# A change to a kernel

A Trainium2 kernel in raw Bass. Each change is traced through the code before it is run; then its result is given, and at the end why.

## The inputs

The reference program's inputs, by name, type and shape:

~~~text
x: float32 [128, 128, 384]
adj: bool [128, 128, 128]
L0_gnn_Wq: float32 [384, 384]
L0_gnn_bq: float32 [384]
L0_gnn_Wk: float32 [384, 384]
L0_gnn_bk: float32 [384]
L0_gnn_Wv: float32 [384, 384]
L0_gnn_bv: float32 [384]
L0_gnn_Wf: float32 [384, 384]
L0_gnn_bf: float32 [384]
L1_gnn_Wq: float32 [384, 384]
L1_gnn_bq: float32 [384]
L1_gnn_Wk: float32 [384, 384]
L1_gnn_bk: float32 [384]
L1_gnn_Wv: float32 [384, 384]
L1_gnn_bv: float32 [384]
L1_gnn_Wf: float32 [384, 384]
L1_gnn_bf: float32 [384]
~~~

## The kernel

This version passes the check below. Parts that the changes do not touch are left out, as marked.

~~~python
from contextlib import ExitStack
import numpy as np
import concourse.bass as bass
from concourse import mybir
F32 = mybir.dt.float32
F16 = mybir.dt.float16
U8 = mybir.dt.uint8
I32 = mybir.dt.int32
ALU = mybir.AluOpType
ACT = mybir.ActivationFunctionType
AX_X = mybir.AxisListType.X
P = 128
EPS = 1e-5
NEG = 9000000000000000.0
LAYERS = 2
def build(nc, x, adj, layers, out):
    GRAPHS, NODES, H = x.shape
    HEADS = 6
    DH = H // HEADS
    KT = H // P
    PER = 4
    TOK = PER * NODES
    GROUPS = GRAPHS // PER
    VW = DH + 2
    PAIRS = HEADS // 2
    assert NODES == P and GROUPS % 2 == 0
    HS = 4.0
    PROJ_TOP = 2.0 ** 12
    OUT_TOP = 2.0 ** 8
    LEAST = 2.0 ** -20
    FIRST, LAST = -3, LAYERS * GROUPS
    AHEAD = 4
    LOOP_AT = 6
    X_BUFFERS = 7
    BODY = 2 * X_BUFFERS
    ROUNDS = (LAST - AHEAD - 3 - LOOP_AT) // BODY
    CONSTS = 11
    JOBS = PER + 2 * KT
    SQ = 32
    QUADS = P // SQ
    RUN = KT * SQ
    PIECES = (((0, 1), (2, 3, 4)), ((5, 6), (7, 8)), ((9, 10), (11, 12, 13)), ((14, 15), (16, 17)))
    JOBS_ENDED = []
# ... lines 44 to 48 left out
    PROJ_BANKS = 3
    def exists(t):
        return 0 <= t <= LAST - 1
    def unit_no(t):
        return min(t, LAST)
    def layer_of(t):
        return 0 if t < AHEAD else 1 if t >= LAST - AHEAD else (t - AHEAD + 1) % 2
    def group_of(t):
        if t < AHEAD:
            return t
        if t >= LAST - AHEAD:
            return t - LAST + GROUPS
        return (t - AHEAD) // 2 if layer_of(t) else (t + AHEAD - 1) // 2
    def first_layer_slot(group):
        return group if group < AHEAD else 2 * group - AHEAD + 1
    def chunks_done(i, part):
        return [p // KT for p in PIECES[i][part] if p % KT == KT - 1]
    def unit_count(t, m, each=1, plus=0):
        return each * unit_no(t) + plus + (m * (each * BODY) if m is not None else 0)
    def group_count(t, m, each=1, plus=0):
        return each * group_of(t) + plus + (m * (each * BODY // 2) if m is not None else 0)
    def adj_count(t, m):
        return 16 * (unit_no(t) // 2 + 1) + (m * (16 * BODY // 2) if m is not None else 0)
    def x_count(group, m):
        return 16 * (group // X_BUFFERS + 1) + (m * 16 if m is not None else 0)
    def ended(kind, n):
        return JOBS_ENDED.index((kind, n))
    def bank_of(kind, n):
        return 0 if kind == "v" else 1 + n % 2
    def held_before(t, kind, n):
        if kind == "v":
            return (t, ended("v", n - 1)) if n else (t - 1, ended("v", PER - 1))
        return (t, ended("qk", n - 2)) if n >= 2 else (t - 1, ended("qk", n - 2 + 2 * KT))
    def wait(eng, sem, value):
        if isinstance(value, int) and value <= 0:
            return
        eng.wait_ge(sem, value)
    def wait_apart(eng, count, sem, value):
        if isinstance(value, int):
            wait(eng, sem, value)
            return
        eng.reg_mov(count, value)
        eng.wait_ge(consts_set, CONSTS)
        eng.wait_ge(sem, count)
    def graph_at(t, i, steps):
        return t + (i + steps) // PER, (i + steps) % PER
    def over_slots(eng, slot):
        for t in range(FIRST + 2, LOOP_AT):
            slot(t, None)
        with eng.Fori(0, ROUNDS) as m:
            for t in range(LOOP_AT, LOOP_AT + BODY):
                slot(t, m)
        for t in range(LOOP_AT + BODY * ROUNDS, LAST + 2):
            slot(t, None)
    with ExitStack() as ctx:
        def sb(name, shape, dt):
            return ctx.enter_context(nc.sbuf_tensor(name, shape, dt))
        def bank(name):
            return ctx.enter_context(nc.psum_tensor(name, [P, 512], F32))
        def sem(name):
            return ctx.enter_context(nc.semaphore(name))
        NAMES = ("q", "k", "v", "f")
        w_raw = [[sb(f"w{n}_raw{l}", [P, KT, H], F32) for n in NAMES] for l in range(LAYERS)]
        w_hi = [[sb(f"w{n}_hi{l}", [P, KT, H], F16) for n in NAMES] for l in range(LAYERS)]
# ... lines 113 to 117 left out
        ones = sb("ones", [P, P], F32)
        ident = sb("ident", [P, P], F32)
        minus_half = sb("minus_half", [P, 1], F32)
        largest = sb("largest", [P, 6], F32)
        largest_all = sb("largest_all", [P, 6], F32)
        bound = sb("bound", [P, 4], F32)
        power = sb("power", [P, 4], F32)
        inverse = sb("inverse", [P, 4], F32)
        w_scale = [sb(f"w_scale{l}", [P, 4], F32) for l in range(LAYERS)]
        b_scale = sb("b_scale", [P, 2], F32)
        both = sb("both", [P, 2], F32)
        exp_scale = [sb(f"exp_scale{l}", [P, 1], F32) for l in range(LAYERS)]
        out_scale = [sb(f"out_scale{l}", [P, 1], F32) for l in range(LAYERS)]
# ... lines 131 to 142 left out
        h_blocks = [sb(f"h_blocks{k}", [P, QUADS, RUN], F32) for k in range(2)]
        h_moved = [sb(f"h_moved{k}", [P, QUADS, RUN], F32) for k in range(2)]
# ... lines 145 to 148 left out
        h_dram = nc.dram_tensor("h_dram", (PER, QUADS, SQ, QUADS, RUN), F32, kind="Internal").ap()
        c_dram = nc.dram_tensor("c_dram", (PER, QUADS, SQ, QUADS, RUN), F32, kind="Internal").ap()
# ... lines 151 to 162 left out
        ct_hi = [sb(f"ct_hi{k}", [P, KT, NODES], F16) for k in range(2)]
        ct_lo = [sb(f"ct_lo{k}", [P, KT, NODES], F16) for k in range(2)]
        ps_scores = [bank("ps_scores0"), bank("ps_scores1")]
        ps_pt = [bank("ps_pt0"), bank("ps_pt1")]
        ps_out = bank("ps_out")
        ps_proj = [bank(f"ps_proj{k}") for k in range(PROJ_BANKS)]
        CAST_ORDER = (2, 0, 1, 3)
        x_loaded = [sem(f"x_loaded{b}") for b in range(X_BUFFERS)]
        adj_loaded = [sem("adj_loaded0"), sem("adj_loaded1")]
        w_loaded = [[sem(f"w{n}_loaded{l}") for n in NAMES] for l in range(LAYERS)]
        b_loaded = [sem("b_loaded0"), sem("b_loaded1")]
        f_loaded = sem("f_loaded")
        consts_set = sem("consts_set")
        ident_set = sem("ident_set")
        setup_chain = sem("setup_chain")
        largest_found = sem("largest_found")
        largest_shared = sem("largest_shared")
        scales_set = sem("scales_set")
        w_hi_set = sem("w_hi_set")
        weights_set = sem("weights_set")
        v_bias_spread = sem("v_bias_spread")
        out_bias_summed = sem("out_bias_summed")
# ... lines 185 to 193 left out
        h_blocked = sem("h_blocked")
        h_kept = [sem(f"h_kept{i}") for i in range(PER)]
        h_back = [sem(f"h_back{i}") for i in range(PER)]
        ht_hi_set = sem("ht_hi_set")
        ht_set = sem("ht_set")
# ... lines 199 to 207 left out
        pt_set = sem("pt_set")
# ... lines 209 to 217 left out
        out_added = sem("out_added")
        stored = [sem(f"stored{i}") for i in range(PER)]
        def x_of(t):
            return x_tile[group_of(t) % X_BUFFERS]
        def moved_in_order(tile):
            return tile[:, :, :].rearrange("p a (c k) -> p c a k", c=KT)
        def in_order(view):
            return view.rearrange("p c (a k) -> p c a k", a=QUADS)
        def head_of(s):
            return 2 * (s % PAIRS) + s // PAIRS
        block = ctx.enter_context(nc.Block())
        @block.sync
        def _(sp):
            count = sp.alloc_register("count")
            def load_x(t, m):
                first = sp.snap(group_count(t, m, PER)) if m is not None else group_count(t, m, PER)
                g = group_of(t)
                if g >= X_BUFFERS:
                    for i in range(PER):
                        wait_apart(sp, count, stored[i], group_count(t, m, 16, 16 * (1 - X_BUFFERS)))
                sp.dma_start(x_of(t)[:, :, :], x[bass.ds(first, PER), :, :].rearrange("b n d -> n b d")
                             ).then_inc(x_loaded[g % X_BUFFERS], 16)
            def load_adj(t, m):
                first = sp.snap(group_count(t, m, PER)) if m is not None else group_count(t, m, PER)
                if unit_no(t) >= 2:
                    wait_apart(sp, count, mask_set, unit_count(t, m, 1, -1))
                sp.dma_start(adj_u8[unit_no(t) % 2][:, :, :],
                             adj[bass.ds(first, PER), :, :].rearrange("b q k -> q b k")
                             ).then_inc(adj_loaded[unit_no(t) % 2], 16)
            def load_weights(l):
                wts = layers[l]
                with nc.allow_non_contiguous_dma(reason="3 x 384 bias values, once a layer"):
                    for j, b in enumerate(("bq", "bk")):
                        sp.dma_start(qk_bias_raw[l][:, j, :], wts[b].rearrange("(c p) -> p c", p=P)).then_inc(b_loaded[l], 16)
                    sp.dma_start(v_bias_raw[l][:, :], wts["bv"].rearrange("(c p) -> p c", p=P)).then_inc(b_loaded[l], 16)
                for j, w in enumerate(("Wq", "Wk", "Wv", "Wf")):
                    sp.dma_start(w_raw[l][j][:, :, :], wts[w].rearrange("(c p) n -> p c n", p=P)).then_inc(w_loaded[l][j], 16)
            def load_out_bias(l):
                wait(sp, out_bias_summed, l)
                sp.dma_start(f_bias_raw[:, :], layers[l]["bf"].rearrange("(a n) -> a n", a=1)).then_inc(f_loaded, 16)
            def keep_blocks(t, i, blocked, blocks, dram, kept, back, m):
                wait_apart(sp, count, back[i], unit_count(t, m, 16 * QUADS))
                wait_apart(sp, count, blocked, unit_count(t, m, PER, i + 1))
                sp.dma_start(dram[i, :, :, :, :].rearrange("a r b n -> (a r) b n"), blocks[i % 2][:, :, :]
                             ).then_inc(kept[i], 16)
            def bring_back(t, i, dram, moved, kept, back, taken, m):
                wait_apart(sp, count, taken, unit_count(t, m, PER, i - 1))
                wait_apart(sp, count, kept[i], unit_count(t, m, 16, 16))
                for quad in range(QUADS):
                    sp.dma_start(moved[i % 2][quad * SQ:(quad + 1) * SQ, :, :],
                                 dram[i, :, :, quad, :].rearrange("a r n -> r a n")).then_inc(back[i], 16)
# ... lines 269 to 275 left out
            def slot(t, m):
                for i in range(PER):
                    cu, ci = graph_at(t, i, -3)
                    hu, hi = graph_at(t, i, 9)
                    su, si = graph_at(t, i, -5)
                    if exists(cu):
                        keep_blocks(cu, ci, c_blocked, c_blocks, c_dram, c_kept, c_back, m)
                    if exists(hu):
                        keep_blocks(hu, hi, h_blocked, h_blocks, h_dram, h_kept, h_back, m)
                    if exists(su) and layer_of(su) == 1:
                        store(su, si, m)
                    if i == 0 and exists(t + 2):
                        load_adj(t + 2, m)
                    if (t, i) == (-1, 0):
                        load_out_bias(1)
                    if i == 3 and exists(t + 4) and layer_of(t + 4) == 0 and group_of(t + 4) >= X_BUFFERS:
                        load_x(t + 4, m)
                    if exists(cu):
                        bring_back(cu, ci, c_dram, c_moved, c_kept, c_back, ct_set, m)
                    if exists(hu):
                        bring_back(hu, hi, h_dram, h_moved, h_kept, h_back, ht_set, m)
            load_x(0, None)
            load_out_bias(0)
            load_weights(0)
            load_x(1, None)
            slot(FIRST, None)
            slot(FIRST + 1, None)
            for group in range(2, X_BUFFERS):
                load_x(first_layer_slot(group), None)
            load_weights(1)
            over_slots(sp, slot)
            for i in range(PER):
                sp.wait_ge(stored[i], 16 * GROUPS)
        @block.gpsimd
        def _(pool):
            count = pool.alloc_register("count")
            def setup(l):
                pool.wait_ge(largest_found, 5 * (l + 1))
                nc.gpsimd.partition_all_reduce(largest_all[:, :], largest[:, :], P,
                                               bass.bass_isa.ReduceOp.max).then_inc(largest_shared, 1)
            def norm(t, i, m):
                done = unit_count(t, m, PER, i + 1)
                wait_apart(pool, count, h_ready, unit_count(t, m, PER, i - 1))
                wait_apart(pool, count, mean_found, done)
                nc.gpsimd.tensor_scalar(var_eps[i % 2][:, :], mean_var[i % 2][:, 1:2], EPS, HS ** -2, ALU.add,
                                        ALU.mult).then_inc(var_ready, 1)
                pool.wait_ge(var_ready, done)
                nc.gpsimd.tensor_tensor(rstd[i % 2][:, :], var_eps[i % 2][:, :], minus_half[:, :], ALU.pow).then_inc(rstd_ready, 1)
                wait_apart(pool, count, rstd_ready, done)
                nc.gpsimd.tensor_scalar(shift[i % 2][:, :], mean_var[i % 2][:, 0:1], rstd[i % 2][:, :], -1.0, ALU.mult,
                                        ALU.mult).then_inc(norm_ready, 1)
# ... lines 327 to 333 left out
            def ctx_lo(t, i, m):
                pool.wait_ge(ct_hi_set, unit_count(t, m, PER, i + 1))
                nc.gpsimd.tensor_tensor(in_order(ct_lo[i % 2][:, :, :]), moved_in_order(c_moved[i % 2]),
                                        in_order(ct_hi[i % 2][:, :, :]), ALU.subtract).then_inc(ct_set, 1)
# ... lines 338 to 342 left out
            def h_lo(t, i, m):
                b, rows = unit_no(t) % 2, slice(i * NODES, (i + 1) * NODES)
                pool.wait_ge(ht_hi_set, unit_count(t, m, PER, i + 1))
                nc.gpsimd.tensor_tensor(in_order(ht_lo[b][:, :, rows]), moved_in_order(h_moved[i % 2]),
                                        in_order(ht_hi[b][:, :, rows]), ALU.subtract).then_inc(ht_set, 1)
            def slot(t, m):
                for i in range(PER):
                    nu, ni = graph_at(t, i, 10)
                    hu, hi = graph_at(t, i, 8)
                    cu, ci = graph_at(t, i, -4)
                    if (t, i) == (FIRST + 1, 2):
                        setup(0)
                    if (t, i) == (0, 1):
                        setup(1)
                    if exists(nu):
                        norm(nu, ni, m)
                    if exists(t + 1):
                        add_out_bias(t + 1, i, m)
                    if exists(cu):
                        ctx_lo(cu, ci, m)
                    if exists(t):
                        subtract_max(t, i, m)
                    if exists(hu):
                        h_lo(hu, hi, m)
            nc.gpsimd.memset(minus_half[:, :], -0.5).then_inc(consts_set, 1)
            nc.gpsimd.memset(ones[:, :], 1.0).then_inc(consts_set, 1)
            nc.gpsimd.memset(ident[:, :], 0.0).then_inc(consts_set, 1)
            for b in range(2):
                for vs, one in ((v_hi, 1.0), (v_lo, 0.0)):
                    nc.gpsimd.memset(vs[b][:, :, :, DH:DH + 1], one).then_inc(consts_set, 1)
                    nc.gpsimd.memset(vs[b][:, :, :, DH + 1:VW], 0.0).then_inc(consts_set, 1)
            pool.wait_ge(consts_set, CONSTS)
            nc.gpsimd.affine_select(out=ident[:, :], in_=ident[:, :], compare_op=ALU.not_equal, fill=1.0,
                                    base=0, pattern=[[-1, P]], channel_multiplier=1).then_inc(ident_set, 1)
            slot(FIRST, None)
            slot(FIRST + 1, None)
            over_slots(pool, slot)
        @block.tensor
        def _(pe):
            def setup(l):
                pe.wait_ge(v_bias_spread, l + 1)
                pe.wait_ge(w_loaded[l][3], 16)
                pe.wait_ge(f_loaded, 16 * (l + 1))
                acc = ps_pt[l][:, 0:H]
                for c in range(KT):
                    pe.matmul(acc, v_bias_wide[:, c, :], w_raw[l][3][:, c, :], start=(c == 0), stop=False)
                pe.matmul(acc, ones[0:1, :], f_bias_raw[0:1, :], start=False, stop=True).then_inc(out_bias_summed, 1)
            def three(acc, a_hi, a_lo, b_hi, b_lo, first=True, last=True):
                pe.matmul(acc, a_hi, b_hi, start=first, stop=False)
                pe.matmul(acc, a_hi, b_lo, start=False, stop=False)
                return pe.matmul(acc, a_lo, b_hi, start=False, stop=last)
            def free_bank(t, kind, n, m):
                held, place = held_before(t, kind, n)
                wait(pe, proj_set, unit_count(held, m, JOBS, place + 1))
            def project_v(t, i, m):
                b, l = unit_no(t) % 2, layer_of(t)
                pe.wait_ge(ht_set, unit_count(t, m, PER, i + 1))
                if unit_no(t) <= AHEAD and i == 0:
                    pe.wait_ge(weights_set, 4 * l + 1)
                free_bank(t, "v", i, m)
                acc = ps_proj[bank_of("v", i)][:, 0:H]
                rows = slice(i * NODES, (i + 1) * NODES)
                for c in range(KT):
                    mm = three(acc, ht_hi[b][:, c, rows], ht_lo[b][:, c, rows], w_hi[l][2][:, c, :],
                               w_lo[l][2][:, c, :], c == 0, c == KT - 1)
                mm.then_inc(projected, 1)
            def project_qk(t, piece, m):
                b, l = unit_no(t) % 2, layer_of(t)
                chunk, c = piece // KT, piece % KT
                if piece == 0:
                    pe.wait_ge(ht_set, unit_count(t, m, PER, PER))
                    if unit_no(t) <= AHEAD:
                        pe.wait_ge(weights_set, 4 * (l + 1))
                if c == 0:
                    free_bank(t, "qk", chunk, m)
                which, cols = chunk // KT, slice((chunk % KT) * P, (chunk % KT + 1) * P)
                mm = three(ps_proj[bank_of("qk", chunk)][:, :], w_hi[l][which][:, c, cols],
                           w_lo[l][which][:, c, cols], ht_hi[b][:, c, :], ht_lo[b][:, c, :], c == 0, c == KT - 1)
                if c == KT - 1:
                    mm.then_inc(projected, 1)
            def turn_probs(t, i, m):
                if (t, i) == (0, 0):
                    pe.wait_ge(out_bias_set, LAYERS)
                wait(pe, pt_set, unit_count(t, m, 2 * PER, 2 * i))
                pe.wait_ge(exp_done, unit_count(t, m, PER, i + 1))
                for s in range(HEADS):
                    mm = pe.transpose(ps_pt[s // PAIRS][:, (s % PAIRS) * P:(s % PAIRS + 1) * P],
                                      probs[i % 2][:, s, :], ident[:, :])
                    if s % PAIRS == PAIRS - 1:
                        mm.then_inc(pt_turned, 1)
            def apply_probs(t, i, m):
                b = unit_no(t) % 2
                ou, oi = graph_at(t, i, -3)
                if exists(ou):
                    pe.wait_ge(out_added, unit_count(ou, m, PER, oi + 1))
                else:
                    wait(pe, ctx_ready, unit_count(t, m, PER, i))
                pe.wait_ge(pt_set, unit_count(t, m, 2 * PER, 2 * i + 2))
                for s in range(HEADS):
                    hd = head_of(s)
                    mm = three(ps_out[:, hd * VW:(hd + 1) * VW], pt_hi[i % 2][:, s, :], pt_lo[i % 2][:, s, :],
                               v_hi[b][:, i, hd, :], v_lo[b][:, i, hd, :])
                mm.then_inc(ctx_summed, 1)
            def score(t, i, m):
                b = unit_no(t) % 2
# ... lines 448 to 451 left out
                for c in range(PAIRS):
                    for q, k, first, last in ((qk_hi, qk_hi, True, False), (qk_hi, qk_lo, False, False),
                                              (qk_lo, qk_hi, False, True)):
                        for odd in range(2):
                            rows = slice(odd * DH, (odd + 1) * DH)
                            mm = pe.matmul(ps_scores[odd][:, c * P:(c + 1) * P], q[b][rows, c, cols],
                                           k[b][rows, KT + c, cols], start=first, stop=last)
                mm.then_inc(scored, 1)
            def output(t, i, m):
                l = layer_of(t)
                cu, ci = graph_at(t, i, 2)
                if exists(cu):
                    pe.wait_ge(ctx_ready, unit_count(cu, m, PER, ci + 1))
                else:
                    pe.wait_ge(out_added, unit_count(t, m, PER, i))
                pe.wait_ge(ct_set, unit_count(t, m, PER, i + 1))
                for c in range(KT):
                    mm = three(ps_out[:, 0:H], ct_hi[i % 2][:, c, :], ct_lo[i % 2][:, c, :], w_hi[l][3][:, c, :],
                               w_lo[l][3][:, c, :], c == 0, c == KT - 1)
                mm.then_inc(out_summed, 1)
            def slot(t, m):
                for i in range(PER):
                    tu, ti = graph_at(t, i, -1)
                    pu, pi = graph_at(t, i, -2)
                    ou, oi = graph_at(t, i, -4)
                    if exists(t + 1):
                        project_v(t + 1, i, m)
                    if exists(t):
                        score(t, i, m)
                    if exists(tu):
                        turn_probs(tu, ti, m)
                    if exists(pu):
                        apply_probs(pu, pi, m)
                    if (t, i) == (-1, 2):
                        setup(1)
                    if exists(t + 1):
                        for piece in PIECES[i][0] + PIECES[i][1]:
                            project_qk(t + 1, piece, m)
                    if exists(ou):
                        output(ou, oi, m)
            pe.wait_ge(ident_set, 1)
            slot(FIRST, None)
            slot(FIRST + 1, None)
            setup(0)
            over_slots(pe, slot)
        @block.scalar
        def _(act):
            def weights_hi(l, j):
                act.wait_ge(scales_set, l + 1)
                nc.scalar.activation(w_hi[l][j][:, :, :], w_raw[l][j][:, :, :], ACT.Copy,
                                     scale=w_scale[l][:, j:j + 1]).then_inc(w_hi_set, 1)
# ... lines 503 to 510 left out
            def relu(t, i, m):
                wait(act, h_blocked, unit_count(t, m, PER, i - 1))
                act.wait_ge(norm_ready, unit_count(t, m, PER, i + 1))
                xs = x_of(t)[:, i, :]
                nc.scalar.activation(h[i % 2][:, :], xs, ACT.Relu, bias=shift[i % 2][:, :],
                                     scale=rstd[i % 2][:, :]).then_inc(h_ready, 1)
            def h_hi(t, i, m):
                b, rows = unit_no(t) % 2, slice(i * NODES, (i + 1) * NODES)
                if i == 0:
                    wait(act, projected, unit_count(t - 2, m, JOBS, JOBS))
                act.wait_ge(h_back[i], unit_count(t, m, 16 * QUADS, 16 * QUADS))
                nc.scalar.activation(in_order(ht_hi[b][:, :, rows]), moved_in_order(h_moved[i % 2]), ACT.Copy
                                     ).then_inc(ht_hi_set, 1)
# ... lines 524 to 529 left out
            def qk_hi_out(t, chunk, m):
                b = unit_no(t) % 2
                act.wait_ge(projected, unit_count(t, m, JOBS, ended("qk", chunk) + 1))
                nc.scalar.activation(qk_hi[b][:, chunk, :], ps_proj[bank_of("qk", chunk)][:, :], ACT.Identity,
                                     bias=qk_bias[layer_of(t)][:, chunk // KT, chunk % KT:chunk % KT + 1]
                                     ).then_inc(proj_hi_set, 1)
# ... lines 536 to 549 left out
            def slot(t, m):
                for i in range(PER):
                    cu, ci = graph_at(t, i, -4)
                    nu, ni = graph_at(t, i, 10)
                    pu, pi = graph_at(t, i, -1)
                    hu, hi = graph_at(t, i, 8)
                    if exists(cu):
                        ctx_hi(cu, ci, m)
                    if exists(nu):
                        relu(nu, ni, m)
                    if t == 1:
                        weights_hi(1, CAST_ORDER[i])
                    if exists(t + 1):
                        v_hi_out(t + 1, i, m)
                    if exists(pu):
                        probs_hi(pu, pi, m)
                    if exists(hu):
                        h_hi(hu, hi, m)
                    if exists(t + 1):
                        for chunk in chunks_done(i, 0):
                            qk_hi_out(t + 1, chunk, m)
                        if i == 2:
                            make_mask(t + 1, m)
                    if exists(t):
                        exp(t, i, m)
                    if exists(t + 1):
                        for chunk in chunks_done(i, 1):
                            qk_hi_out(t + 1, chunk, m)
            slot(FIRST, None)
            slot(FIRST + 1, None)
            for j in CAST_ORDER:
                weights_hi(0, j)
            over_slots(act, slot)
        @block.vector
        def _(dve):
            count = dve.alloc_register("count")
            chained = [0]
            def then(instruction):
                chained[0] += 1
                instruction.then_inc(setup_chain, 1)
                dve.wait_ge(setup_chain, chained[0])
            def spread_biases(l):
                dve.wait_ge(b_loaded[l], 48)
                if l:
                    dve.wait_ge(out_bias_summed, l)
                for c in range(KT):
                    ins = nc.vector.tensor_scalar(v_bias_wide[:, c, :], ones[:, :], v_bias_raw[l][:, c:c + 1], None,
                                                  ALU.mult)
                ins.then_inc(v_bias_spread, 1)
                nc.vector.tensor_reduce(largest[:, 4:6], qk_bias_raw[l][:, :, :], AX_X, ALU.max,
                                        apply_absolute_value=True).then_inc(largest_found, 1)
            def find_largest(l, j):
                dve.wait_ge(w_loaded[l][j], 16)
                nc.vector.tensor_reduce(largest[:, j:j + 1], w_raw[l][j][:, :, :].rearrange("p c n -> p (c n)"),
                                        AX_X, ALU.max, apply_absolute_value=True).then_inc(largest_found, 1)
            def find_scales(l):
                dve.wait_ge(largest_shared, l + 1)
                then(nc.vector.tensor_scalar(bound[:, 0:3], largest_all[:, 0:3], float(H), LEAST, ALU.mult, ALU.max))
                nc.vector.tensor_scalar(bound[:, 3:4], largest_all[:, 3:4], LEAST, None, ALU.max)
                then(nc.vector.tensor_tensor(bound[:, 0:2], bound[:, 0:2], largest_all[:, 4:6], ALU.add))
                then(nc.vector.tensor_scalar(power[:, :].bitcast(I32), bound[:, :].bitcast(I32), 0x7F800000, None,
                                             ALU.bitwise_and))
                nc.vector.tensor_tensor(both[:, :], power[:, 0:4:2], power[:, 1:4:2], ALU.mult)
                then(nc.vector.reciprocal(inverse[:, :], power[:, :]))
                nc.vector.tensor_scalar(w_scale[l][:, 0:3], inverse[:, 0:3], PROJ_TOP, None, ALU.mult)
                nc.vector.tensor_scalar(w_scale[l][:, 3:4], inverse[:, 3:4], OUT_TOP, None, ALU.mult)
                nc.vector.tensor_scalar(b_scale[:, :], inverse[:, 0:2], PROJ_TOP * HS, None, ALU.mult)
                nc.vector.tensor_scalar(out_scale[l][:, :], both[:, 1:2], 1.0 / (PROJ_TOP * HS * OUT_TOP), None,
                                        ALU.mult)
                then(nc.vector.tensor_scalar(exp_scale[l][:, :], both[:, 0:1],
                                             float(DH) ** -0.5 / (PROJ_TOP * HS) ** 2, None, ALU.mult))
                then(nc.vector.reciprocal(exp_inverse[:, :], exp_scale[l][:, :]))
                nc.vector.tensor_scalar(mask_scale[l][:, :], exp_inverse[:, :], NEG, None, ALU.mult)
                nc.vector.tensor_scalar(mask_shift[l][:, :], exp_inverse[:, :], -NEG, None, ALU.mult)
                for j in range(2):
                    ins = nc.vector.tensor_scalar(qk_bias[l][:, j, :], qk_bias_raw[l][:, j, :], b_scale[:, j:j + 1],
                                                  None, ALU.mult)
                ins.then_inc(scales_set, 1)
            def weights_lo(l, j):
                dve.wait_ge(w_hi_set, 4 * l + CAST_ORDER.index(j) + 1)
                nc.vector.scalar_tensor_tensor(out=w_lo[l][j][:, :, :], in0=w_raw[l][j][:, :, :],
                                               scalar=w_scale[l][:, j:j + 1], in1=w_hi[l][j][:, :, :],
                                               op0=ALU.mult, op1=ALU.subtract).then_inc(weights_set, 1)
            def keep_out_bias(l):
                dve.wait_ge(out_bias_summed, l + 1)
                nc.vector.tensor_copy(out_bias[l][:, :], ps_pt[l][:, 0:H]).then_inc(out_bias_set, 1)
            def statistics(t, i, m):
                done = unit_count(t, m, PER, i + 1)
                g = group_of(t)
                wait(dve, norm_ready, unit_count(t, m, PER, i - 1))
                if layer_of(t) == 0 and i == 0:
                    dve.wait_ge(x_loaded[g % X_BUFFERS], x_count(g, m))
                if layer_of(t) == 1:
                    dve.wait_ge(out_added, unit_count(first_layer_slot(g), m, PER, i + 1))
                xs = x_of(t)[:, i, :]
                nc.vector.bn_stats(stats[i % 2][:, :], xs).then_inc(stats_found, 1)
                wait_apart(dve, count, stats_found, done)
                nc.vector.bn_aggr(mean_var[i % 2][:, :], stats[i % 2][:, :]).then_inc(mean_found, 1)
            def turn_blocks(out, view):
                return nc.vector.transpose(out.rearrange("p b (c k) -> p b c k", c=KT),
                                           view.rearrange("p (c b r) -> p b c r", c=KT, b=QUADS))
            def h_turn(t, i, m):
                du, di = graph_at(t, i, -2)
                if exists(du):
                    wait_apart(dve, count, h_kept[di], unit_count(du, m, 16, 16))
                wait_apart(dve, count, h_ready, unit_count(t, m, PER, i + 1))
                turn_blocks(h_blocks[i % 2][:, :, :], h[i % 2][:, :]).then_inc(h_blocked, 1)
            def ctx_turn(t, i, m):
                du, di = graph_at(t, i, -2)
                if exists(du):
                    wait_apart(dve, count, c_kept[di], unit_count(du, m, 16, 16))
                wait_apart(dve, count, ctx_ready, unit_count(t, m, PER, i + 1))
                turn_blocks(c_blocks[i % 2][:, :, :], ctx_n[i % 2][:, :, :].rearrange("p a d -> p (a d)")
                            ).then_inc(c_blocked, 1)
# ... lines 664 to 676 left out
            def qk_lo_out(t, chunk, m):
                b = unit_no(t) % 2
                dve.wait_ge(proj_hi_set, unit_count(t, m, JOBS, ended("qk", chunk) + 1))
                nc.vector.scalar_tensor_tensor(
                    out=qk_lo[b][:, chunk, :], in0=ps_proj[bank_of("qk", chunk)][:, :],
                    scalar=qk_bias[layer_of(t)][:, chunk // KT, chunk % KT:chunk % KT + 1],
                    in1=qk_hi[b][:, chunk, :], op0=ALU.add, op1=ALU.subtract).then_inc(proj_set, 1)
            def normalise(t, i, m):
                done = unit_count(t, m, PER, i + 1)
                dve.wait_ge(ctx_summed, done)
                summed = ps_out[:, 0:HEADS * VW].rearrange("p (a d) -> p a d", a=HEADS)
                nc.vector.reciprocal(row_rcp[:, :].rearrange("p (a o) -> p a o", o=1),
                                     summed[:, :, DH:DH + 1]).then_inc(rcp_ready, 1)
                dve.wait_ge(rcp_ready, done)
                nc.vector.tensor_tensor(ctx_n[i % 2][:, :, :], summed[:, :, 0:DH],
                                        row_rcp[:, :].rearrange("p (a o) -> p a o", o=1)
                                        .to_broadcast([P, HEADS, DH]), ALU.mult).then_inc(ctx_ready, 1)
# ... lines 694 to 703 left out
            def add_residual(t, i, m):
                l = layer_of(t)
                dve.wait_ge(res_ready, unit_count(t, m, PER, i + 1))
                dve.wait_ge(out_summed, unit_count(t, m, PER, i + 1))
                xs = x_of(t)[:, i, :]
                nc.vector.scalar_tensor_tensor(out=xs, in0=ps_out[:, 0:H], scalar=out_scale[l][:, :], in1=xs,
                                               op0=ALU.mult, op1=ALU.add).then_inc(out_added, 1)
            def slot(t, m):
                for i in range(PER):
                    hu, hi = graph_at(t, i, 9)
                    ou, oi = graph_at(t, i, -5)
                    pu, pi = graph_at(t, i, -1)
                    cu, ci = graph_at(t, i, -2)
                    su, si = graph_at(t, i, 11)
                    if (t, i) == (FIRST + 1, 2):
                        spread_biases(0)
                        for j in range(4):
                            find_largest(0, j)
                        find_scales(0)
                    if exists(hu):
                        h_turn(hu, hi, m)
                    if exists(ou):
                        add_residual(ou, oi, m)
                    if exists(su):
                        statistics(su, si, m)
                    if exists(t + 1):
                        v_lo_out(t + 1, i, m)
                    if exists(t):
                        mask_and_max(t, i, m)
                    if exists(pu):
                        probs_lo(pu, pi, m)
                    if exists(cu):
                        normalise(cu, ci, m)
                        ctx_turn(cu, ci, m)
                    if (t, i) == (-1, 0):
                        spread_biases(1)
                    if t == -1:
                        find_largest(1, i)
                    if t == 1:
                        weights_lo(1, CAST_ORDER[i])
                    if exists(t + 1):
                        for chunk in chunks_done(i, 0) + chunks_done(i, 1):
                            qk_lo_out(t + 1, chunk, m)
                    if (t, i) == (0, 2):
                        find_scales(1)
                    if (t, i) == (-1, 3):
                        keep_out_bias(1)
            dve.wait_ge(consts_set, CONSTS)
            slot(FIRST, None)
            slot(FIRST + 1, None)
            for j in CAST_ORDER:
                weights_lo(0, j)
            keep_out_bias(0)
            over_slots(dve, slot)
_WEIGHTS = ("Wq", "bq", "Wk", "bk", "Wv", "bv", "Wf", "bf")
def kernel(**inputs):
    import concourse.bacc as bacc
    from concourse.bass_utils import run_bass_kernel_spmd
    nc = bacc.Bacc("TRN2", target_bir_lowering=False, num_devices=1)
    arrays, aps = {}, {}
    for name, a in inputs.items():
        a = np.ascontiguousarray(a)
        arrays[f"in_{name}"] = a
        aps[name] = nc.dram_tensor(f"in_{name}", a.shape, mybir.dt.from_np(a.dtype), kind="ExternalInput").ap()
    out = nc.dram_tensor("out_x", inputs["x"].shape, F32, kind="ExternalOutput").ap()
    layers = [{w: aps[f"L{l}_gnn_{w}"] for w in _WEIGHTS} for l in range(LAYERS)]
    build(nc, aps["x"], aps["adj"], layers, out)
    r = run_bass_kernel_spmd(nc, [arrays], core_ids=[0])
    return r.results[0]["out_x"]
~~~

## The check

Each version is built for the chip and then run in the instruction-level simulator with its race detector on. The run must end, and the outputs must be finite and agree with the reference within bounds. A version can fail by a data race, a semaphore race, a deadlock, NaN or inf, wrong values, a read of memory that it has not written, or a refusal by the build. The simulator fills memory that was never written with NaN and refuses most reads of bytes that still belong to an earlier tile.

## Change 1, to the kernel above

~~~diff
--- before.py
+++ after.py
@@ -28,7 +28,7 @@
     PROJ_TOP = 2.0 ** 12
     OUT_TOP = 2.0 ** 8
     LEAST = 2.0 ** -20
-    FIRST, LAST = -3, LAYERS * GROUPS
+    FIRST, LAST = -1, LAYERS * GROUPS
     AHEAD = 4
     LOOP_AT = 6
     X_BUFFERS = 7
@@ -93,7 +93,7 @@
     def graph_at(t, i, steps):
         return t + (i + steps) // PER, (i + steps) % PER
     def over_slots(eng, slot):
-        for t in range(FIRST + 2, LOOP_AT):
+        for t in range(FIRST, LOOP_AT):
             slot(t, None)
         with eng.Fori(0, ROUNDS) as m:
             for t in range(LOOP_AT, LOOP_AT + BODY):
@@ -120,6 +120,8 @@
         minus_half = sb("minus_half", [P, 1], F32)
         largest = sb("largest", [P, 6], F32)
         largest_all = sb("largest_all", [P, 6], F32)
+        peak = sb("peak", [6, 1], F32)
+        peaks = sb("peaks", [6, 6], F32)
         bound = sb("bound", [P, 4], F32)
         power = sb("power", [P, 4], F32)
         inverse = sb("inverse", [P, 4], F32)
@@ -176,6 +178,8 @@
         ident_set = sem("ident_set")
         setup_chain = sem("setup_chain")
         largest_found = sem("largest_found")
+        largest_turned = sem("largest_turned")
+        peaks_set = sem("peaks_set")
         largest_shared = sem("largest_shared")
         scales_set = sem("scales_set")
         w_hi_set = sem("w_hi_set")
@@ -219,6 +223,8 @@
         stored = [sem(f"stored{i}") for i in range(PER)]
         def x_of(t):
             return x_tile[group_of(t) % X_BUFFERS]
+        def out_bank(t, i):
+            return ps_out if t < LAST - 2 else ps_proj[i % 2]
         def moved_in_order(tile):
             return tile[:, :, :].rearrange("p a (c k) -> p c a k", c=KT)
         def in_order(view):
@@ -244,14 +250,15 @@
                 sp.dma_start(adj_u8[unit_no(t) % 2][:, :, :],
                              adj[bass.ds(first, PER), :, :].rearrange("b q k -> q b k")
                              ).then_inc(adj_loaded[unit_no(t) % 2], 16)
-            def load_weights(l):
+            def load_biases(l):
                 wts = layers[l]
                 with nc.allow_non_contiguous_dma(reason="3 x 384 bias values, once a layer"):
                     for j, b in enumerate(("bq", "bk")):
                         sp.dma_start(qk_bias_raw[l][:, j, :], wts[b].rearrange("(c p) -> p c", p=P)).then_inc(b_loaded[l], 16)
                     sp.dma_start(v_bias_raw[l][:, :], wts["bv"].rearrange("(c p) -> p c", p=P)).then_inc(b_loaded[l], 16)
-                for j, w in enumerate(("Wq", "Wk", "Wv", "Wf")):
-                    sp.dma_start(w_raw[l][j][:, :, :], wts[w].rearrange("(c p) n -> p c n", p=P)).then_inc(w_loaded[l][j], 16)
+            def load_weight(l, j):
+                sp.dma_start(w_raw[l][j][:, :, :], layers[l]["W" + NAMES[j]].rearrange("(c p) n -> p c n", p=P)
+                             ).then_inc(w_loaded[l][j], 16)
             def load_out_bias(l):
                 wait(sp, out_bias_summed, l)
                 sp.dma_start(f_bias_raw[:, :], layers[l]["bf"].rearrange("(a n) -> a n", a=1)).then_inc(f_loaded, 16)
@@ -287,32 +294,43 @@
                     if i == 0 and exists(t + 2):
                         load_adj(t + 2, m)
                     if (t, i) == (-1, 0):
-                        load_out_bias(1)
-                    if i == 3 and exists(t + 4) and layer_of(t + 4) == 0 and group_of(t + 4) >= X_BUFFERS:
+                        load_weight(1, 0)
+                    if (t, i) == (-1, 1):
+                        load_weight(1, 1)
+                    if i == 3 and exists(t + 4) and layer_of(t + 4) == 0:
                         load_x(t + 4, m)
                     if exists(cu):
                         bring_back(cu, ci, c_dram, c_moved, c_kept, c_back, ct_set, m)
                     if exists(hu):
                         bring_back(hu, hi, h_dram, h_moved, h_kept, h_back, ht_set, m)
             load_x(0, None)
+            load_biases(0)
+            for j in CAST_ORDER:
+                load_weight(0, j)
             load_out_bias(0)
-            load_weights(0)
+            for i in range(2):
+                keep_blocks(0, i, h_blocked, h_blocks, h_dram, h_kept, h_back, None)
+            for i in range(2):
+                bring_back(0, i, h_dram, h_moved, h_kept, h_back, ht_set, None)
             load_x(1, None)
-            slot(FIRST, None)
-            slot(FIRST + 1, None)
-            for group in range(2, X_BUFFERS):
-                load_x(first_layer_slot(group), None)
-            load_weights(1)
+            for i in range(2, PER):
+                keep_blocks(0, i, h_blocked, h_blocks, h_dram, h_kept, h_back, None)
+            load_adj(0, None)
+            for i in range(2, PER):
+                bring_back(0, i, h_dram, h_moved, h_kept, h_back, ht_set, None)
+            load_x(2, None)
+            load_biases(1)
+            load_out_bias(1)
+            keep_blocks(1, 0, h_blocked, h_blocks, h_dram, h_kept, h_back, None)
+            load_weight(1, 3)
+            bring_back(1, 0, h_dram, h_moved, h_kept, h_back, ht_set, None)
+            load_weight(1, 2)
             over_slots(sp, slot)
             for i in range(PER):
                 sp.wait_ge(stored[i], 16 * GROUPS)
         @block.gpsimd
         def _(pool):
             count = pool.alloc_register("count")
-            def setup(l):
-                pool.wait_ge(largest_found, 5 * (l + 1))
-                nc.gpsimd.partition_all_reduce(largest_all[:, :], largest[:, :], P,
-                                               bass.bass_isa.ReduceOp.max).then_inc(largest_shared, 1)
             def norm(t, i, m):
                 done = unit_count(t, m, PER, i + 1)
                 wait_apart(pool, count, h_ready, unit_count(t, m, PER, i - 1))
@@ -350,10 +368,6 @@
                     nu, ni = graph_at(t, i, 10)
                     hu, hi = graph_at(t, i, 8)
                     cu, ci = graph_at(t, i, -4)
-                    if (t, i) == (FIRST + 1, 2):
-                        setup(0)
-                    if (t, i) == (0, 1):
-                        setup(1)
                     if exists(nu):
                         norm(nu, ni, m)
                     if exists(t + 1):
@@ -374,12 +388,22 @@
             pool.wait_ge(consts_set, CONSTS)
             nc.gpsimd.affine_select(out=ident[:, :], in_=ident[:, :], compare_op=ALU.not_equal, fill=1.0,
                                     base=0, pattern=[[-1, P]], channel_multiplier=1).then_inc(ident_set, 1)
-            slot(FIRST, None)
-            slot(FIRST + 1, None)
+            for i in range(PER):
+                norm(0, i, None)
+            for i in range(PER):
+                h_lo(0, i, None)
+            for i in range(2):
+                norm(1, i, None)
             over_slots(pool, slot)
         @block.tensor
         def _(pe):
-            def setup(l):
+            def turn_largest(l):
+                pe.wait_ge(largest_found, 5 * (l + 1))
+                pe.transpose(ps_out[0:6, 0:P], largest[:, :], ident[:, :]).then_inc(largest_turned, 1)
+            def share_largest(l):
+                pe.wait_ge(peaks_set, l + 1)
+                pe.matmul(ps_out[:, 0:6], ones[0:6, :], peaks[:, :], start=True, stop=True).then_inc(largest_shared, 1)
+            def sum_out_bias(l):
                 pe.wait_ge(v_bias_spread, l + 1)
                 pe.wait_ge(w_loaded[l][3], 16)
                 pe.wait_ge(f_loaded, 16 * (l + 1))
@@ -398,7 +422,7 @@
                 b, l = unit_no(t) % 2, layer_of(t)
                 pe.wait_ge(ht_set, unit_count(t, m, PER, i + 1))
                 if unit_no(t) <= AHEAD and i == 0:
-                    pe.wait_ge(weights_set, 4 * l + 1)
+                    pe.wait_ge(weights_set, 4 * l + CAST_ORDER.index(2) + 1)
                 free_bank(t, "v", i, m)
                 acc = ps_proj[bank_of("v", i)][:, 0:H]
                 rows = slice(i * NODES, (i + 1) * NODES)
@@ -411,8 +435,8 @@
                 chunk, c = piece // KT, piece % KT
                 if piece == 0:
                     pe.wait_ge(ht_set, unit_count(t, m, PER, PER))
-                    if unit_no(t) <= AHEAD:
-                        pe.wait_ge(weights_set, 4 * (l + 1))
+                if c == 0 and chunk % KT == 0 and unit_no(t) <= AHEAD:
+                    pe.wait_ge(weights_set, 4 * l + CAST_ORDER.index(chunk // KT) + 1)
                 if c == 0:
                     free_bank(t, "qk", chunk, m)
                 which, cols = chunk // KT, slice((chunk % KT) * P, (chunk % KT + 1) * P)
@@ -433,7 +457,7 @@
             def apply_probs(t, i, m):
                 b = unit_no(t) % 2
                 ou, oi = graph_at(t, i, -3)
-                if exists(ou):
+                if exists(ou) and ou < LAST - 2:
                     pe.wait_ge(out_added, unit_count(ou, m, PER, oi + 1))
                 else:
                     wait(pe, ctx_ready, unit_count(t, m, PER, i))
@@ -459,14 +483,16 @@
                 mm.then_inc(scored, 1)
             def output(t, i, m):
                 l = layer_of(t)
-                cu, ci = graph_at(t, i, 2)
-                if exists(cu):
+                if t < LAST - 2:
+                    cu, ci = graph_at(t, i, 2)
                     pe.wait_ge(ctx_ready, unit_count(cu, m, PER, ci + 1))
                 else:
-                    pe.wait_ge(out_added, unit_count(t, m, PER, i))
+                    wait(pe, out_added, unit_count(t, m, PER, i - 1))
                 pe.wait_ge(ct_set, unit_count(t, m, PER, i + 1))
+                if unit_no(t) <= AHEAD and i == 0:
+                    pe.wait_ge(weights_set, 4 * l + CAST_ORDER.index(3) + 1)
                 for c in range(KT):
-                    mm = three(ps_out[:, 0:H], ct_hi[i % 2][:, c, :], ct_lo[i % 2][:, c, :], w_hi[l][3][:, c, :],
+                    mm = three(out_bank(t, i)[:, 0:H], ct_hi[i % 2][:, c, :], ct_lo[i % 2][:, c, :], w_hi[l][3][:, c, :],
                                w_lo[l][3][:, c, :], c == 0, c == KT - 1)
                 mm.then_inc(out_summed, 1)
             def slot(t, m):
@@ -482,17 +508,21 @@
                         turn_probs(tu, ti, m)
                     if exists(pu):
                         apply_probs(pu, pi, m)
-                    if (t, i) == (-1, 2):
-                        setup(1)
+                    if (t, i) == (0, 0):
+                        sum_out_bias(1)
                     if exists(t + 1):
                         for piece in PIECES[i][0] + PIECES[i][1]:
                             project_qk(t + 1, piece, m)
                     if exists(ou):
                         output(ou, oi, m)
+                    if (t, i) == (-1, 3):
+                        turn_largest(1)
+                    if (t, i) == (0, 0):
+                        share_largest(1)
             pe.wait_ge(ident_set, 1)
-            slot(FIRST, None)
-            slot(FIRST + 1, None)
-            setup(0)
+            turn_largest(0)
+            share_largest(0)
+            sum_out_bias(0)
             over_slots(pe, slot)
         @block.scalar
         def _(act):
@@ -575,10 +605,18 @@
                     if exists(t + 1):
                         for chunk in chunks_done(i, 1):
                             qk_hi_out(t + 1, chunk, m)
-            slot(FIRST, None)
-            slot(FIRST + 1, None)
-            for j in CAST_ORDER:
-                weights_hi(0, j)
+            for i in range(PER):
+                relu(0, i, None)
+            for i in range(2):
+                h_hi(0, i, None)
+            weights_hi(0, CAST_ORDER[0])
+            weights_hi(0, CAST_ORDER[1])
+            h_hi(0, 2, None)
+            weights_hi(0, CAST_ORDER[2])
+            h_hi(0, 3, None)
+            weights_hi(0, CAST_ORDER[3])
+            for i in range(2):
+                relu(1, i, None)
             over_slots(act, slot)
         @block.vector
         def _(dve):
@@ -588,22 +626,28 @@
                 chained[0] += 1
                 instruction.then_inc(setup_chain, 1)
                 dve.wait_ge(setup_chain, chained[0])
-            def spread_biases(l):
+            def spread_v_bias(l):
                 dve.wait_ge(b_loaded[l], 48)
-                if l:
-                    dve.wait_ge(out_bias_summed, l)
+                wait(dve, out_bias_summed, l)
                 for c in range(KT):
                     ins = nc.vector.tensor_scalar(v_bias_wide[:, c, :], ones[:, :], v_bias_raw[l][:, c:c + 1], None,
                                                   ALU.mult)
                 ins.then_inc(v_bias_spread, 1)
+            def find_largest_bias(l):
+                dve.wait_ge(b_loaded[l], 48)
                 nc.vector.tensor_reduce(largest[:, 4:6], qk_bias_raw[l][:, :, :], AX_X, ALU.max,
                                         apply_absolute_value=True).then_inc(largest_found, 1)
             def find_largest(l, j):
                 dve.wait_ge(w_loaded[l][j], 16)
                 nc.vector.tensor_reduce(largest[:, j:j + 1], w_raw[l][j][:, :, :].rearrange("p c n -> p (c n)"),
                                         AX_X, ALU.max, apply_absolute_value=True).then_inc(largest_found, 1)
+            def find_peaks(l):
+                dve.wait_ge(largest_turned, l + 1)
+                then(nc.vector.tensor_reduce(peak[:, :], ps_out[0:6, 0:P], AX_X, ALU.max))
+                nc.vector.tensor_scalar(peaks[:, :], ident[0:6, 0:6], peak[:, :], None, ALU.mult).then_inc(peaks_set, 1)
             def find_scales(l):
                 dve.wait_ge(largest_shared, l + 1)
+                then(nc.vector.tensor_copy(largest_all[:, :], ps_out[:, 0:6]))
                 then(nc.vector.tensor_scalar(bound[:, 0:3], largest_all[:, 0:3], float(H), LEAST, ALU.mult, ALU.max))
                 nc.vector.tensor_scalar(bound[:, 3:4], largest_all[:, 3:4], LEAST, None, ALU.max)
                 then(nc.vector.tensor_tensor(bound[:, 0:2], bound[:, 0:2], largest_all[:, 4:6], ALU.add))
@@ -706,7 +750,7 @@
                 dve.wait_ge(res_ready, unit_count(t, m, PER, i + 1))
                 dve.wait_ge(out_summed, unit_count(t, m, PER, i + 1))
                 xs = x_of(t)[:, i, :]
-                nc.vector.scalar_tensor_tensor(out=xs, in0=ps_out[:, 0:H], scalar=out_scale[l][:, :], in1=xs,
+                nc.vector.scalar_tensor_tensor(out=xs, in0=out_bank(t, i)[:, 0:H], scalar=out_scale[l][:, :], in1=xs,
                                                op0=ALU.mult, op1=ALU.add).then_inc(out_added, 1)
             def slot(t, m):
                 for i in range(PER):
@@ -715,11 +759,6 @@
                     pu, pi = graph_at(t, i, -1)
                     cu, ci = graph_at(t, i, -2)
                     su, si = graph_at(t, i, 11)
-                    if (t, i) == (FIRST + 1, 2):
-                        spread_biases(0)
-                        for j in range(4):
-                            find_largest(0, j)
-                        find_scales(0)
                     if exists(hu):
                         h_turn(hu, hi, m)
                     if exists(ou):
@@ -736,24 +775,44 @@
                         normalise(cu, ci, m)
                         ctx_turn(cu, ci, m)
                     if (t, i) == (-1, 0):
-                        spread_biases(1)
-                    if t == -1:
-                        find_largest(1, i)
+                        find_largest_bias(1)
+                    if (t, i) == (-1, 1):
+                        find_largest(1, 3)
+                        find_largest(1, 2)
+                        spread_v_bias(1)
+                    if (t, i) == (-1, 2):
+                        find_largest(1, 0)
+                    if (t, i) == (-1, 3):
+                        find_largest(1, 1)
+                    if (t, i) == (0, 0):
+                        find_peaks(1)
+                        keep_out_bias(1)
+                    if (t, i) == (0, 1):
+                        find_scales(1)
                     if t == 1:
                         weights_lo(1, CAST_ORDER[i])
                     if exists(t + 1):
                         for chunk in chunks_done(i, 0) + chunks_done(i, 1):
                             qk_lo_out(t + 1, chunk, m)
-                    if (t, i) == (0, 2):
-                        find_scales(1)
-                    if (t, i) == (-1, 3):
-                        keep_out_bias(1)
             dve.wait_ge(consts_set, CONSTS)
-            slot(FIRST, None)
-            slot(FIRST + 1, None)
+            for i in range(PER):
+                statistics(0, i, None)
+                if i >= 2:
+                    h_turn(0, i - 2, None)
+            find_largest_bias(0)
+            for j in CAST_ORDER:
+                find_largest(0, j)
+            spread_v_bias(0)
+            find_peaks(0)
+            find_scales(0)
+            h_turn(0, 2, None)
+            h_turn(0, 3, None)
             for j in CAST_ORDER:
                 weights_lo(0, j)
             keep_out_bias(0)
+            for i in range(3):
+                statistics(1, i, None)
+            h_turn(1, 0, None)
             over_slots(dve, slot)
 _WEIGHTS = ("Wq", "bq", "Wk", "bk", "Wv", "bv", "Wf", "bf")
 def kernel(**inputs):
~~~

### Trace

1. The diff in order.
 - `FIRST` becomes -1 and `over_slots` starts at `FIRST`; slots -3 and -2 become straight-line code on every engine.
 - New SBUF `peak`, `peaks`; new semaphores `largest_turned`, `peaks_set`.
 - `out_bank` sends outputs of units from LAST-2 on to `ps_proj[i % 2]`.
 - SP: `load_biases` and `load_weight` split up; `load_x` is issued at slot t+4 for every layer-0 group; prologue loads reordered.
 - Pool: `partition_all_reduce` removed; prologue of `norm` and `h_lo`.
 - PE: `turn_largest` and `share_largest` use `ps_out`; `sum_out_bias(1)` moves to slot (0,0); `weights_set` waits become finer; `apply_probs` and `output` waits change.
 - ACT: prologue of `relu`, `h_hi`, `weights_hi`.
 - DVE: `find_peaks`, a `ps_out` copy in `find_scales`, setup of layer 1 spread over slots -1 and 0.

2. Do the straight-line prologues cover the removed slots? DVE `statistics` uses 11 steps: the old slots -3 and -2 gave (0,0)..(0,3),(1,0)..(1,2), and the new code gives the same. `h_turn` uses 9 steps: (0,0)..(0,3),(1,0), also the same. `norm` gives (0,0)..(1,1), `h_lo` unit 0, and SP keeps and returns (0,0)..(1,0). `load_adj(0)` is issued by hand and slot -1 issues unit 1. The coverage matches.

3. Could the prologue deadlock? `relu(0,2)` needs `h_blocked` 1, from `h_turn(0,0)`, which DVE issues after `statistics(0,2)`; that needs `norm_ready` 1. `norm(0,3)` needs `h_ready` 2. DVE then reduces the weights, whose loads SP issued before its first wait on `h_blocked`. PE turns at `largest_found` 5, DVE gives `peaks_set` 1, PE gives `largest_shared` 1, and `find_scales(0)` proceeds. `h_turn(0,2)` needs `h_kept[0]` 16; SP `keep_blocks(0,0)` supplies it. `bring_back(0,2)` needs `ht_set` 1 from `h_lo(0,0)`, which needs `h_hi(0,0)`. `load_out_bias(1)` needs `out_bias_summed` 1, which PE reaches without SP's later items. `relu(1,1)` needs `norm_ready` 6, hence `statistics(1,1)`, after `weights_lo` with `w_hi_set` up to 4, all earlier on ACT. `bring_back(1,0)` needs `ht_set` 3 and `h_kept[0]` 32. Every wait is met.

4. Do the x loads arrive in time? Slot -1 loads unit 3, slot 1 unit 5 (group 4), slot 3 group 5, slot 5 group 6, slot 7 group 7. `statistics(t+3,0)` falls at slot (t,1), one slot after its load was issued, and waits on `x_loaded`. This closes.

5. Are the new operands legal and written? `pe.transpose(ps_out[0:6, 0:P], largest[:, :], ident[:, :])` has six stationary columns; all six columns of `largest` are written before count 5. `ones[0:6, :]` against `peaks` contracts over 6 partitions to [128,6]. DVE reads `ident` after `largest_turned`, which follows PE's `ident_set` wait. The diagonal times ones returns each peak to all partitions. No GpSimd access touches PSUM.

6. Does layer 1 setup progress? Slot -1 gives `largest_found` 10 from the bias and weights 3, 2, 0, 1; loads of 0 and 1 are in SP slots (-1,0),(-1,1), and DVE reads them in (-1,2),(-1,3). `turn_largest(1)` ends PE slot (-1,3). At (0,0) DVE runs `find_peaks(1)` and `keep_out_bias(1)`; PE ran `sum_out_bias(1)` earlier in that slot and shares at its end. `turn_probs(0,0)` waits `out_bias_set` 2, which protects `ps_pt[1]`. No cycle appears.

7. Who reuses `ps_out` during setup? `turn_largest(1)` waits for `largest_found` 10, raised by DVE after the layer-0 copy finished under `then`. `share_largest(1)` follows `peaks_set` 2, after the reduce finished. The layer-1 copy, `then(nc.vector.tensor_copy(largest_all[:, :], ps_out[:, 0:6]))`, runs in DVE slot (0,1), after `probs_lo(0,0)` in that slot.

8. What holds the next PE write to `ps_out` behind that copy? It is `apply_probs(0,0)` in PE slot (0,2), writing columns from 0 on. `graph_at(0,0,-3)` is (-1,1), so the else branch runs: `wait(pe, ctx_ready, unit_count(t, m, PER, i))` has value 0 and is skipped. The rest is `pe.wait_ge(pt_set, ...)` at 2. `probs_hi` and `probs_lo` are left out, but `probs_lo` stands ahead of `find_scales(1)` in DVE's order for graph (0,0), so `pt_set` 2 cannot follow the copy.

9. Do earlier PE waits order it indirectly? `project_v(1,2)` waits `ht_set` 7 and, through `free_bank`, for job v1, done by `v_lo_out(1,1)`, ahead of the copy in the same DVE slot. `JOBS_ENDED` is left out; DVE's issue order is v0, qk0, v1, qk1, qk2, v2, so v1 is place 2 and the count 13. Chunks 1 and 2, which follow the copy, are not needed. `turn_probs(0,1)` waits `pt_set` 2 and `exp_done` 2. ACT's `exp(0,1)` depends on the maximum of (0,1), taken by `mask_and_max(0,1)` before the copy. Its neighbours need `statistics(2,3)` and `h_turn(2,1)`, from DVE slot (0,0). `score(0,2)` is partly left out; its printed needs are projections of unit 0 and a freed score bank, both earlier too. `scales_set` 2 is waited on by ACT only at slot 1. No printed edge runs from the copy to the write.

10. Is the copy safe by engine order? The reader is DVE and the writer TensorE. The Trainium skill states that engines are independent processors ordered only by semaphores, and that a TensorE write with a VectorE read of one bank × quadrant is a PSUM collision. The transposes of `turn_probs(0,1)` give the copy time, but time is no order.

11. Does the tail hold? Output (LAST-2,0) goes to `ps_proj[0]` in slot LAST-1, after the projections of LAST-1, whose results `score` presumably awaits (partly left out). `out_added` at i-1 frees the bank of i-2. `apply_probs(LAST-2,2)` waits `out_added` of (LAST-3,3), and later ones wait on `ctx_ready` of the preceding graph. Outputs before LAST-2 still wait for two contexts ahead. The printed waits give no second fault.

12. Weighing: the prologue, loads, values and tail hold on the printed lines. The first fault is at the first `apply_probs`: its matmuls into `ps_out` have no order after DVE's copy of the shared layer-1 maxima. The forecast is a data race on that bank; the residual doubt is the unseen waits of `score`.

Verdict before the run: it fails with a data race (chance of passing: 30 in 100).

### Result

The version failed with a data race.

~~~text
PsumBankConflict: PSUM bank conflict (core 0): PE WRITE(ps_out) and the earlier DVE READ(ps_out) both use PSUM bank 4, partitions 0-31, and nothing orders them: the earlier instruction is DVE instruction #120 and engine PE is only synchronized with DVE instructions through #119.
Prior Instruction I-23725 : DVE TensorCopy wait:S[largest_shared]>=2 out=[dt.float32@largest_all_set:[[6, 128], [1, 6]]] in=[dt.float32@ps_out_set:[[512, 128], [1, 6]]]  update:S[setup_chain]++1
Current Instruction I-7343 :  PE Matmult wait:S[pt_set]>=2 out=[dt.float32@ps_out_set:[[512, 128], [1, 66]]] in=[dt.float16@v_hi0_set:[[1584, 128], [1, 66]], dt.float16@pt_hi0_set:[[768, 128], [1, 128]]] start_tensor_calc=True stop_tensor_calc=False tile_size=(128, 128) tile_position=(0, 0) 
~~~

## Why change 1 failed

Another version passed the same check. Against the failing version:

~~~diff
--- before.py
+++ after.py
@@ -399,6 +399,7 @@
         def _(pe):
             def turn_largest(l):
                 pe.wait_ge(largest_found, 5 * (l + 1))
+                wait(pe, scales_set, l)
                 pe.transpose(ps_out[0:6, 0:P], largest[:, :], ident[:, :]).then_inc(largest_turned, 1)
             def share_largest(l):
                 pe.wait_ge(peaks_set, l + 1)
@@ -461,6 +462,8 @@
                     pe.wait_ge(out_added, unit_count(ou, m, PER, oi + 1))
                 else:
                     wait(pe, ctx_ready, unit_count(t, m, PER, i))
+                if (t, i) == (0, 0):
+                    pe.wait_ge(scales_set, LAYERS)
                 pe.wait_ge(pt_set, unit_count(t, m, 2 * PER, 2 * i + 2))
                 for s in range(HEADS):
                     hd = head_of(s)
~~~

The change moves the sharing of the maxima from Pool onto PE and `ps_out`. In DVE slot (0,1), `find_scales(1)` runs `nc.vector.tensor_copy(largest_all[:, :], ps_out[:, 0:6])`, the message's TensorCopy waiting `largest_shared`>=2.

PE's next write to that bank is `apply_probs(0,0)` in slot (0,2). `graph_at(0,0,-3)` is (-1,1), which does not exist, and `ctx_ready` at 0 is skipped by `wait`. What remains is `pt_set` at 2, the wait on the reported Matmult. PE is thereby synchronized with DVE through #119; the copy is #120.

The lines of `apply_probs` passed before because setup used `partition_all_reduce` and left `ps_out` alone, so no earlier reader existed.

The second hunk's `pe.wait_ge(scales_set, LAYERS)` is a cure: `scales_set` reaches 2 at the end of `find_scales(1)`, after the copy completed under `then`. The first hunk's wait adds nothing here, since `largest_found` 10 already follows the layer-0 copy.

The deciding rule is in the message and the Trainium skill's PSUM page: a TensorE write and a VectorE read of one bank and quadrant must be ordered. A run on a chip could go wrong: an overlap raises `PSUM_COLLISION` and can spoil the read; how often the two overlap was not measured.

The trace in hindsight. Step 8 decided it, with steps 9 and 10 closing the indirect orders; the message names the same copy and matmul.

Step 1 is false in "`load_x` is issued at slot t+4 for every layer-0 group": it is issued in slot t for unit t+4, and groups 0 to 2 are loaded in the prologue. Step 4 uses the right slots.

Steps 8 and 9 rested partly on the left-out `probs_hi`, `probs_lo`, `score` and `JOBS_ENDED`; the message's "through #119" settles that none of them orders the copy. Step 11 leaned on the unseen `score`; the other version's pass supports the tail in the simulator only.

To carry over. When setup work is moved onto a PSUM bank that the main loop also writes, check that the loop's first write waits for the setup's last read, above all where that first trip's usual wait has value 0 and is skipped.
